# A change to a kernel

A Trainium2 kernel in Tile for eight cores. Each change is traced through the code before it is run; then its result is given, and at the end why.

## The inputs

From the reference program:

~~~python
kernel_name = 'mk_seq_preln_d2_jaxref_r4_ba83b3'
~~~

The reference program's inputs, by name, type and shape, before any split over the cores:

~~~text
L0_attn_x: bfloat16 [8, 512, 256]
L0_attn_Wq: bfloat16 [256, 256]
L0_attn_Aq: bfloat16 [256, 8]
L0_attn_Bq: bfloat16 [8, 256]
L0_attn_Wk: bfloat16 [256, 256]
L0_attn_Ak: bfloat16 [256, 8]
L0_attn_Bk: bfloat16 [8, 256]
L0_attn_Wv: bfloat16 [256, 256]
L0_attn_Av: bfloat16 [256, 8]
L0_attn_Bv: bfloat16 [8, 256]
L0_attn_Wp: bfloat16 [256, 256]
L0_ffn_gate_w: bfloat16 [8, 256]
L0_ffn_gate_bank: bfloat16 [8, 256, 512]
L0_ffn_up_bank: bfloat16 [8, 256, 512]
L0_ffn_down_bank: bfloat16 [8, 512, 256]
L1_attn_W_in: bfloat16 [3072, 256]
L1_attn_b_in: bfloat16 [3072]
L1_attn_W_out: bfloat16 [256, 1024]
L1_attn_b_out: bfloat16 [256]
L1_ffn_w_gate: bfloat16 [704, 256]
L1_ffn_w_up: bfloat16 [704, 256]
L1_ffn_w_down: bfloat16 [256, 704]
~~~

## The kernel

This version passes the check below.

~~~python
import numpy as np
from concourse import mybir
F32 = mybir.dt.float32
BF16 = mybir.dt.bfloat16
AF = mybir.ActivationFunctionType
ALU = mybir.AluOpType
AX = mybir.AxisListType
U16 = mybir.dt.uint16
T = 512
NT = 4
D = 256
GR = 128
Z_LO, Z_HI = 1e-25, 1e25
NE, NO = 8, 3
NSLOT = GR * (NE + NO)
ALL8 = ("core_a", "core_b", "hbm")
def input_shard_spec():
    return {
        "L0_attn_x": (ALL8, None, None),
        "L1_attn_W_in": (ALL8, None),
        "L1_attn_W_out": (None, ALL8),
        "L1_ffn_w_gate": (ALL8, None),
        "L1_ffn_w_up": (ALL8, None),
        "L1_ffn_w_down": (ALL8, None),
    }
def _bf16_split(v, n):
    import ml_dtypes
    parts, rest = [], np.asarray(v, np.float64)
    for _ in range(n):
        p = rest.astype(np.float32).astype(ml_dtypes.bfloat16)
        parts.append(p)
        rest = rest - p.astype(np.float64)
    return parts
def _consts():
    import ml_dtypes
    bf = ml_dtypes.bfloat16
    start = 2.0 ** (-(2.0 ** (-(np.log2(16) - 3))))
    slopes = np.array([start * start**i for i in range(16)])
    kaug = np.zeros((128, 4, T), bf)
    qaug = np.zeros((128, 1), np.float32)
    j = np.arange(T)
    for h in range(16):
        g, p = divmod(h, 4)
        parts = _bf16_split(-slopes[h] * j, 3)
        for r in range(3):
            kaug[32 * p + 16 + r, g, :] = parts[r]
    for p in range(4):
        qaug[32 * p + 16 : 32 * p + 19, 0] = 1.0
    f = np.arange(32, dtype=np.float32) / 31.0
    theta = (10000.0**f).astype(np.float32)
    pos = np.arange(T, dtype=np.float32)[None, :] / theta[:, None]
    cos = np.tile(np.cos(pos), (4, 1)).astype(bf)
    sn = np.sin(pos)
    sin = np.concatenate([sn, -sn, sn, -sn], 0).astype(bf)
    ident = np.eye(128).astype(bf)
    mask = (np.arange(128)[None, :] >= np.arange(128)[:, None]).astype(bf)
    tri = (np.arange(128)[None, :] > np.arange(128)[:, None]).astype(bf)
    identf = np.eye(128).astype(np.float32)
    mneg = np.where(np.arange(128)[None, :] > np.arange(128)[:, None], -1e30, 0.0).astype(bf)
    iota = np.tile(np.arange(GR * NE, dtype=np.uint16)[None, :], (128, 1))
    pidx = (np.arange(128)[:, None] + 128 * np.arange(NE)[None, :]).astype(np.float32)
    low = np.zeros((8, 8), np.float32)
    low[np.arange(8)[:, None] > np.arange(8)[None, :]] = 1.0
    sml = np.zeros((128, 88), np.float32)
    sml[:, 0:8] = np.arange(8, 0, -1)
    sml[:, 8:16] = GR * np.arange(8)
    sml[:, 16:80] = low.reshape(1, 64)
    sml[:, 80:88] = np.arange(8)
    cbf = np.concatenate([ident, mask, tri, mneg], 1)
    cs = np.concatenate([cos, sin], 1)
    cf = np.concatenate([qaug, pidx, sml, np.full((128, 4), -0.5, np.float32)], 1)
    return dict(cbf=cbf, cs=cs, cf=cf, identf=identf, iota=iota, kaug=kaug)
def kernel(tc, ins, outs):
    nc = tc.nc
    C = {k: nc.inline_tensor(v, name="cst_" + k) for k, v in _consts().items()}
    with tc.sbuf_pool(name="flags", bufs=1) as FP:
        rcs = FP.tile([128, 2, NT, 16], F32, name="rcs")
        flags = FP.tile([1, 8, 16], BF16, name="flags")
        bad = FP.tile([1, 1], F32, name="bad")
        badi = FP.tile([1, 1], mybir.dt.int32, name="badi")
        _body(tc, ins, outs[0], C, (rcs, flags, FP))
        nc.vector.tensor_reduce(out=bad[:], in_=flags[:].rearrange("p r f -> p (r f)"), axis=AX.X, op=ALU.max)
        nc.vector.tensor_copy(out=badi[:], in_=bad[:])
        rv = nc.values_load(badi[0:1, 0:1], min_val=0, max_val=1)
        with tc.If(rv > 0):
            _body(tc, ins, outs[0], C, None)
def _body(tc, ins, out, C, guard):
    import contextlib
    from concourse import bass
    nc = tc.nc
    with contextlib.ExitStack() as es:
        P1 = es.enter_context(tc.sbuf_pool(name="p1", bufs=1))
        W2 = es.enter_context(tc.sbuf_pool(name="w2", bufs=2))
        W4 = es.enter_context(tc.sbuf_pool(name="w4", bufs=5))
        PB = es.enter_context(tc.psum_pool(name="pb", bufs=2))
        PS = es.enter_context(tc.psum_pool(name="ps", bufs=1))
        p0cm = tc.sbuf_pool(name="p0", bufs=1)
        P0 = p0cm.__enter__()
        def big(dt=F32, n=1024):
            return PB.tile([128, n], dt, name="pbig", tag="pbig")
        flip = [0]
        def small(shape=(128, 512), dt=F32, tag="C"):
            if tag == "C":
                flip[0] ^= 1
                tag = "C%d" % flip[0]
            return PS.tile(list(shape), dt, name="ps" + tag, tag=tag)
        def cload(name, shape, dt, eng, pool=P1):
            t = pool.tile(shape, dt, name="c_" + name)
            eng.dma_start(out=t[:], in_=C[name][:])
            return t
        def sync_dep(a, b):
            tc.add_manual_dep(a.ins, b.ins.name, mybir.DependencyInfo(mybir.DependencyClass.Sync, mybir.DependencyReason.DATA), reason="order")
        warm = P0.tile([128, 1], F32, name="warm")
        nc.gpsimd.memset(warm[:], 1.0)
        nc.gpsimd.tensor_tensor(out=warm[:], in0=warm[:], in1=warm[:], op=ALU.pow)
        cbf = P1.tile([128, 4, 128], BF16, name="cbf")
        nc.scalar.dma_start(out=cbf[:].rearrange("p a b -> p (a b)"), in_=C["cbf"][:])
        ident, mask, tri, mneg = (cbf[:, i, :] for i in range(4))
        xb = P0.tile([128, NT, D], BF16, name="xb")
        nc.sync.dma_start(out=xb[:], in_=ins["L0_attn_x"][0].rearrange("(t p) d -> p t d", p=128))
        wnat = {n: P0.tile([128, 2, D], BF16, name="wnat" + n) for n in "qkv"}
        anat = P0.tile([128, 3, 2, 8], BF16, name="anat")
        bnat = P0.tile([8, 3, D], BF16, name="bnat")
        def ldw(n, eng):
            eng.dma_start(out=wnat[n][:], in_=ins["L0_attn_W" + n][:, :].rearrange("(c p) d -> p c d", p=128))
        def lda(n, eng):
            eng.dma_start(out=anat[:, "qkv".index(n)], in_=ins["L0_attn_A" + n][:, :].rearrange("(c p) r -> p c r", p=128))
            eng.dma_start(out=bnat[:, "qkv".index(n)], in_=ins["L0_attn_B" + n][:, :])
        ldw("q", nc.scalar)
        lda("q", nc.sync)
        lda("k", nc.sync)
        ldw("k", nc.sync)
        lda("v", nc.scalar)
        ldw("v", nc.scalar)
        cf = P1.tile([128, 101], F32, name="cf")
        nc.sync.dma_start(out=cf[:], in_=C["cf"][:])
        qaug, pidx, sml, mhalf = cf[:, 0:1], cf[:, 1:9], cf[:, 9:97], cf[:, 97:101]
        kaug = cload("kaug", [128, 4, T], BF16, nc.sync, P0)
        wp = P0.tile([128, 2, D], BF16, name="wp")
        nc.sync.dma_start(out=wp[:], in_=ins["L0_attn_Wp"][:, :].rearrange("(c p) d -> p c d", p=128))
        gw = P0.tile([8, D], BF16, name="gw")
        nc.sync.dma_start(out=gw[:], in_=ins["L0_ffn_gate_w"][:, :])
        win_s = P0.tile([128, 3, D], BF16, name="win_s")
        nc.sync.dma_start(out=win_s[:], in_=ins["L1_attn_W_in"][:, :].rearrange("(c p) d -> p c d", p=128))
        wo_s = P0.tile([128, 2, 128], BF16, name="wo_s")
        nc.sync.dma_start(out=wo_s[:], in_=ins["L1_attn_W_out"][:, :].rearrange("(c p) d -> p c d", p=128))
        NF = 512 + 704
        fw = P0.tile([88, NF], BF16, name="fw")
        bqk = P1.tile([24, 128], BF16, name="bqk")
        bo = P1.tile([1, D], BF16, name="bo")
        cs = P1.tile([128, 2 * T], BF16, name="cs")
        bT = P1.tile([128, 16], F32, name="bT")
        bvT = P1.tile([128, 8], BF16, name="bvT")
        crow = P1.tile([1, D], BF16, name="crow")
        cosT, sinT = cs[:, 0:T], cs[:, T : 2 * T]
        ones = P1.tile([128, 128], BF16, name="ones")
        nc.vector.memset(ones[:], 1.0)
        gball = P1.tile([128, 8, 2, 512], BF16, name="gball", tag="m0")
        uball = P1.tile([128, 8, 2, 512], BF16, name="uball", tag="m1")
        dball = P1.tile([128, 8, 4, D], BF16, name="dball", tag="m2")
        x = P1.tile([128, NT, D], F32, name="x")
        def ln_tile(t, tag):
            st = W2.tile([128, 6], F32, name="st", tag="st" + tag)
            mv = W2.tile([128, 2], F32, name="mv", tag="mv" + tag)
            nc.vector.bn_stats(out=st[:], in_=x[:, t, :])
            nc.vector.bn_aggr(out=mv[:], in_=st[:])
            rs = W2.tile([128, 1], F32, name="rs", tag="rs" + tag)
            nc.vector.tensor_scalar_add(rs[:], mv[:, 1:2], 1e-5)
            rstd = W2.tile([128, 1], F32, name="rstd", tag="rstd" + tag)
            nc.gpsimd.tensor_tensor(out=rstd[:], in0=rs[:], in1=mhalf[:, 0:1], op=ALU.pow)
            return mv, rstd
        def normalize(dst, t, tag, src=None):
            mv, rstd = ln_tile(t, tag)
            return nc.vector.tensor_scalar(out=dst, in0=x[:, t, :] if src is None else src, scalar1=mv[:, 0:1], scalar2=rstd[:, 0:1], op0=ALU.subtract, op1=ALU.mult)
        def transposed(dst, src, eng, tag="C"):
            pt = small((128, 2, 128), BF16, tag)
            for c in range(2):
                nc.tensor.transpose(pt[:, c, :], src[:, c * 128 : c * 128 + 128], ident)
            if eng is nc.scalar:
                return nc.scalar.copy(out=dst, in_=pt[:])
            return eng.tensor_copy(out=dst, in_=pt[:])
        wqk = {n: P0.tile([128, 2, 16, 32], BF16, name="wT" + n) for n in "qk"}
        for n in "qk":
            nc.gpsimd.memset(wqk[n][:], 0.0)
        wvT = P0.tile([128, 2, D], BF16, name="wTv")
        xn = P0.tile([128, NT, D], BF16, name="xn", tag="xn")
        xT0 = P0.tile([128, 2, T], BF16, name="xT", tag="xT")
        st = P0.tile([128, NT, 6], F32, name="st0")
        mv = P0.tile([128, NT, 2], F32, name="mv0")
        rs = P0.tile([128, NT], F32, name="rs0")
        rstd = P0.tile([128, NT], F32, name="rstd0")
        for t in range(NT):
            nc.vector.bn_stats(out=st[:, t, :], in_=xb[:, t, :])
        for t in range(NT):
            nc.vector.bn_aggr(out=mv[:, t, :], in_=st[:, t, :])
        nc.vector.tensor_scalar_add(rs[:], mv[:, :, 1], 1e-5)
        nc.gpsimd.tensor_tensor(out=rstd[:], in0=rs[:], in1=mhalf, op=ALU.pow)
        va = P0.tile([128, NT, 16, 17], BF16, name="va")
        nc.gpsimd.memset(va[:], 1.0)
        aT = P0.tile([8, 3, D], BF16, name="aT")
        pa = small((8, 3, D), BF16)
        for n in range(3):
            for c in range(2):
                nc.tensor.transpose(pa[:, n, c * 128 : (c + 1) * 128], anat[:, n, c, :], ident)
        nc.vector.tensor_scalar_mul(aT[:], pa[:], 2.0)
        for ni, n in enumerate("qkv"):
            pw = small((128, 2, D), tag="AB"[ni] if ni < 2 else "C")
            for kc in range(2):
                for oc in range(2):
                    nc.tensor.matmul(pw[:, kc, oc * 128 : oc * 128 + 128], lhsT=wnat[n][:, oc, kc * 128 : kc * 128 + 128], rhs=ident, start=kc + oc == 0, stop=False)
            for kc in range(2):
                nc.tensor.matmul(pw[:, kc, :], lhsT=bnat[:, ni, kc * 128 : kc * 128 + 128], rhs=aT[:, ni, :], start=False, stop=kc == 1)
            if n == "v":
                nc.scalar.copy(out=wvT[:], in_=pw[:])
            else:
                for kc in range(2):
                    (nc.scalar.copy if kc else nc.vector.tensor_copy)(out=wqk[n][:, kc, :, 0:16], in_=pw[:, kc, :].rearrange("p (h e) -> p h e", e=16))
        for t in range(NT):
            nc.vector.tensor_scalar(out=xn[:, t, :], in0=xb[:, t, :], scalar1=mv[:, t, 0:1], scalar2=rstd[:, t : t + 1], op0=ALU.subtract, op1=ALU.mult)
            last = transposed(xT0[:, :, t * 128 : t * 128 + 128], xn[:, t, :], nc.scalar if t % 2 else nc.vector)
        def rcp(layer, t, h, n):
            if guard is None:
                return W2.tile([128, n], F32, name="rc%d" % n)[:]
            return guard[0][:, layer, t, h : h + n]
        NPAIR = (4, 2, 1, 1)
        def attn_tile(t, score, score_nat, pv, scale, mask_eng):
            w = (t + 1) * 128
            if guard is None:
                for pr in range(8):
                    for i in range(2):
                        ps = big()
                        score_nat(ps[:, 0:w], i, pr)
                        nc.tensor.matmul(ps[:, t * 128 : w], lhsT=ident, rhs=mneg, start=False, stop=True)
                        nm = W2.tile([128, 1], F32, name="nm")
                        nc.vector.tensor_reduce(out=nm[:], in_=ps[:, 0:w], axis=AX.X, op=ALU.max)
                        nc.vector.tensor_scalar_mul(nm[:], nm[:], -scale)
                        pn = W4.tile([128, 2, 512], BF16, name="pn", tag="pt")
                        nc.scalar.activation(out=pn[:, 0, 0:w], in_=ps[:, 0:w], func=AF.Exp, scale=scale, bias=nm[:, 0:1])
                        pT = small((128, 4, 128), BF16)
                        for kb in range(t + 1):
                            nc.tensor.transpose(pT[:, kb, :], pn[:, 0, kb * 128 : kb * 128 + 128], ident)
                        nc.vector.tensor_copy(out=pn[:, 1, 0:w], in_=pT[:, 0 : t + 1, :].rearrange("p k q -> p (k q)"))
                        pv(pr, i, [(kb, pn[:, 1, kb * 128 : kb * 128 + 128]) for kb in range(t + 1)])
                return
            for u in range(8 // NPAIR[t]):
                prs = range(u * NPAIR[t], (u + 1) * NPAIR[t])
                ps = big()
                for pi, pr in enumerate(prs):
                    for kb in range(t + 1):
                        for i in range(2):
                            o = i * 512 + pi * w + kb * 128
                            pm = mask_eng is None and kb == t
                            if pm:
                                nc.tensor.matmul(ps[:, o : o + 128], lhsT=mneg, rhs=ident, start=True, stop=False)
                            score(ps[:, o : o + 128], i, pr, kb, not pm)
                pt = W4.tile([128, 2, 512], BF16, name="pt", tag="pt")
                tot = NPAIR[t] * w
                nc.scalar.activation(out=pt[:, :, 0:tot], in_=ps[:].rearrange("p (i n) -> p i n", i=2)[:, :, 0:tot], func=AF.Exp, scale=scale)
                if mask_eng is not None:
                    dg = pt[:, :, 0:tot].rearrange("p i (a n) -> p i a n", n=w)[:, :, :, t * 128 : w]
                    mb = mask.unsqueeze(1).unsqueeze(1).broadcast_to([128, 2, NPAIR[t], 128])
                    mask_eng.tensor_tensor(out=dg, in0=dg, in1=mb, op=ALU.mult)
                for pi, pr in enumerate(prs):
                    for i in range(2):
                        pv(pr, i, [(kb, pt[:, i, pi * w + kb * 128 : pi * w + kb * 128 + 128]) for kb in range(t + 1)])
        qT = P0.tile([128, 4, T], BF16, name="qT")
        kT = P0.tile([128, 4, T], BF16, name="kT")
        for g in range(4):
            pq = small()
            for kc in range(2):
                nc.tensor.matmul(pq[:], lhsT=wqk["q"][:, kc, 4 * g : 4 * g + 4, :].rearrange("p h e -> p (h e)"), rhs=xT0[:, kc, :], start=kc == 0, stop=kc == 1)
            nc.scalar.activation(out=qT[:, g, :], in_=pq[:], func=AF.Identity, bias=qaug[:, 0:1], scale=0.25)
            pk = small()
            for kc in range(2):
                nc.tensor.matmul(pk[:], lhsT=wqk["k"][:, kc, 4 * g : 4 * g + 4, :].rearrange("p h e -> p (h e)"), rhs=xT0[:, kc, :], start=kc == 0, stop=kc == 1)
            nc.vector.tensor_tensor(out=kT[:, g, :], in0=pk[:], in1=kaug[:, g, :], op=ALU.add)
        for t in range(NT):
            pv_ = small((128, D))
            for kc in range(2):
                nc.tensor.matmul(pv_[:], lhsT=xT0[:, kc, t * 128 : t * 128 + 128], rhs=wvT[:, kc, :], start=kc == 0, stop=kc == 1)
            nc.vector.tensor_copy(out=va[:, t, :, 0:16], in_=pv_[:].rearrange("p (h e) -> p h e", e=16))
        wpT = P0.tile([128, 2, D], BF16, name="wpT")
        pp = small((128, 2, D), BF16)
        for g in range(2):
            for c in range(2):
                nc.tensor.transpose(pp[:, g, c * 128 : c * 128 + 128], wp[:, c, g * 128 : g * 128 + 128], ident)
        nc.scalar.copy(out=wpT[:], in_=pp[:])
        gwT = P1.tile([128, 2, 8], BF16, name="gwT")
        pg = small((128, 2, 8), BF16)
        for c in range(2):
            nc.tensor.transpose(pg[:, c, :], gw[:, c * 128 : c * 128 + 128], ident[0:8, 0:8])
        nc.vector.tensor_copy(out=gwT[:], in_=pg[:])
        nc.gpsimd.tensor_copy(out=x[:], in_=xb[:])
        nc.gpsimd.memset(fw[:, 512:1216], 1.0)
        def after(i_):
            sync_dep(i_, last)
        identf = P0.tile([128, 128], F32, name="identf")
        iota = P0.tile([128, GR * NE], U16, name="iota")
        after(nc.sync.dma_start(out=identf[:], in_=C["identf"][:]))
        after(nc.sync.dma_start(out=iota[:], in_=C["iota"][:]))
        for e in range(0, 8, 2):
            for d_, nm in ((gball, "gate"), (uball, "up"), (dball, "down")):
                after(nc.sync.dma_start(out=d_[:, e : e + 2], in_=ins["L0_ffn_%s_bank" % nm][e : e + 2].rearrange("e (c p) h -> p e c h", p=128)))
        after(nc.sync.dma_start(out=fw[:, 0:256], in_=ins["L1_ffn_w_gate"][:, :]))
        after(nc.sync.dma_start(out=fw[:, 256:512], in_=ins["L1_ffn_w_up"][:, :]))
        after(nc.sync.dma_start(out=fw[0:32, 512:1216], in_=ins["L1_ffn_w_down"][:, :]))
        after(nc.sync.dma_start(out=cs[:], in_=C["cs"][:]))
        after(nc.sync.dma_start(out=bqk[:], in_=ins["L1_attn_b_in"][:].rearrange("(c p) -> c p", p=128)))
        after(nc.sync.dma_start(out=bo[:], in_=ins["L1_attn_b_out"][:].unsqueeze(0)))
        pay_a = [P0.tile([128, 384], BF16, name="pay_a%d" % kc) for kc in range(2)]
        pay_o = P0.tile([128, D], BF16, name="pay_o")
        pay_g = P0.tile([128, 2, 2, 88], BF16, name="pay_g")
        pay_d = P0.tile([88, 8, 32], BF16, name="pay_d")
        ev_a = [P1.tile([128, 8, 384], BF16, name="ev_a%d" % kc) for kc in range(2)]
        ev_o = P1.tile([128, 8, D], BF16, name="ev_o")
        ev_g = P1.tile([128, 8, 2, 2, 88], BF16, name="ev_g")
        ev_d = P1.tile([88, 8, 8, 32], BF16, name="ev_d")
        def quant(dst, src, parts, ncol, pool, tag, meng, segs, gate):
            nb = ncol // 16
            blk = lambda a: a.rearrange("p (b e) -> p b e", e=16)
            sc = pool.tile([parts, nb], F32, name="qsc", tag=tag + "sc")
            sync_dep(nc.vector.tensor_reduce(out=sc[:], in_=blk(src), axis=AX.X, op=ALU.max, apply_absolute_value=True), gate)
            nc.vector.tensor_scalar(out=sc[:], in0=sc[:], scalar1=1.0 / 6.0, scalar2=1e-12, op0=ALU.mult, op1=ALU.max)
            ri = pool.tile([parts, nb], F32, name="qri", tag=tag + "ri")
            nc.vector.reciprocal(ri[:], sc[:])
            nc.vector.tensor_scalar(out=ri[:], in0=ri[:], scalar1=1.0 - 2.0**-22, scalar2=None, op0=ALU.mult)
            xs = pool.tile([parts, ncol], F32, name="qx", tag=tag + "x")
            meng.tensor_tensor(out=blk(xs[:]), in0=blk(src), in1=ri[:].unsqueeze(2).broadcast_to([parts, nb, 16]), op=ALU.mult)
            cc = pool.tile([parts, ncol], F32, name="qc", tag=tag + "c")
            nc.scalar.activation(out=cc[:], in_=xs[:], func=AF.Abs, scale=float(2**22))
            xr = pool.tile([parts, ncol], F32, name="qr", tag=tag + "r")
            nc.vector.scalar_tensor_tensor(out=xr[:], in0=cc[:], scalar=float(2**22), in1=xs[:], op0=ALU.max, op1=ALU.add)
            nc.vector.scalar_tensor_tensor(out=xs[:], in0=cc[:], scalar=float(2**22), in1=xr[:], op0=ALU.max, op1=ALU.subtract, reverse1=True)
            b0 = 0
            for n_ in segs:
                sb_ = slice(b0, b0 + n_)
                meng.tensor_tensor(out=dst[:, b0 * 16 : b0 * 16 + n_ * 16].rearrange("p (e b) -> p b e", b=n_), in0=blk(xs[:])[:, sb_], in1=sc[:, sb_].unsqueeze(2).broadcast_to([parts, n_, 16]), op=ALU.mult)
                b0 += n_
        def fquant(dst, src, nb, tag, meng):
            n = nb * 16
            eb = lambda a: a.rearrange("p (e b) -> p e b", b=nb)
            bc = lambda a: a.unsqueeze(1).broadcast_to([128, 16, nb])
            am = F3.tile([128, nb], F32, name="am", tag=tag + "am")
            nc.vector.tensor_reduce(out=am[:], in_=src.rearrange("p (e b) -> p b e", b=nb), axis=AX.X, op=ALU.max, apply_absolute_value=True)
            sc = F3.tile([128, nb], BF16, name="sc", tag=tag + "sc")
            nc.vector.tensor_scalar(out=sc[:], in0=am[:], scalar1=1.0 / 6.0, scalar2=1e-12, op0=ALU.mult, op1=ALU.max)
            ri = F3.tile([128, nb], BF16, name="ri", tag=tag + "ri")
            with nc.allow_low_precision("block scales in bf16"):
                nc.vector.reciprocal(ri[:], sc[:])
            xs = F3.tile([128, n], BF16, name="xs", tag=tag + "xs")
            nc.vector.tensor_tensor(out=eb(xs[:]), in0=eb(src), in1=bc(ri[:]), op=ALU.mult)
            cu = F3.tile([128, n], U16, name="cu", tag=tag + "cu")
            nc.vector.tensor_scalar(out=cu[:], in0=xs[:].bitcast(U16), scalar1=0x7F80, scalar2=0x0040, op0=ALU.bitwise_and, op1=ALU.bitwise_or)
            nc.vector.tensor_scalar(out=cu[:], in0=cu[:], scalar1=float(0x3FC0), scalar2=float(0x300), op0=ALU.max, op1=ALU.add)
            cb_ = cu[:].bitcast(BF16)
            nc.vector.tensor_tensor(out=xs[:], in0=xs[:], in1=cb_, op=ALU.add)
            nc.vector.tensor_tensor(out=xs[:], in0=xs[:], in1=cb_, op=ALU.subtract)
            meng.tensor_tensor(out=eb(dst), in0=eb(xs[:]), in1=bc(sc[:]), op=ALU.mult)
        def prep_attn_weights():
            for kc in range(2):
                pw = small((128, 384), BF16, "B")
                for c in range(3):
                    nc.tensor.transpose(pw[:, c * 128 : c * 128 + 128], win_s[:, c, kc * 128 : kc * 128 + 128], ident)
                nc.vector.tensor_copy(out=pay_a[kc][:], in_=pw[:])
            pw = small((128, D), BF16, "B")
            for c in range(2):
                nc.tensor.transpose(pw[:, c * 128 : c * 128 + 128], wo_s[:, c, :], ident)
            nc.vector.tensor_copy(out=pay_o[:], in_=pw[:])
            with tc.collective(replica_groups=[list(range(8))], shared_outs=[ev_a[0][:], ev_a[1][:], ev_o[:]], sems=1) as cc:
                (recv,) = cc.sems
                for dst, src in ((ev_a[0][:], pay_a[0][:]), (ev_a[1][:], pay_a[1][:]), (ev_o[:], pay_o[:])):
                    cc.remote_dma_broadcast_einops(dst, src, remote_sem=recv, repeat="R p f -> S p R f")
                cc.wait_inc(recv, 48, acquire=[ev_a[0][:], ev_a[1][:], ev_o[:]])
        def prep_ffn_weights(routed):
            fq = P0.tile([88, NF], BF16, name="fq")
            quant(fq[:], fw[:], 88, NF, P0, "wq", nc.gpsimd, (16, 16, 44), routed)
            pw = small((128, 4, 88), BF16, "B")
            for m in range(2):
                for kc in range(2):
                    nc.tensor.transpose(pw[:, 2 * m + kc, :], fq[:, m * 256 + kc * 128 : m * 256 + kc * 128 + 128], ident[0:88, 0:88])
            nc.vector.tensor_copy(out=pay_g[:].rearrange("p m c f -> p (m c) f"), in_=pw[:])
            pw = small((88, 8, 32), BF16, "B")
            for c in range(8):
                nc.tensor.transpose(pw[:, c, :], fq[0:32, 512 + c * 88 : 512 + c * 88 + 88], ident[0:32, 0:32])
            nc.vector.tensor_copy(out=pay_d[:], in_=pw[:])
            with tc.collective(replica_groups=[list(range(8))], shared_outs=[ev_g[:], ev_d[:]], sems=1) as cc:
                (recv,) = cc.sems
                fl = lambda t, s: t[:].rearrange(s)
                cc.remote_dma_broadcast_einops(fl(ev_g, "p r m c f -> p r (m c f)"), fl(pay_g, "p m c f -> p (m c f)"), remote_sem=recv, repeat="R p f -> S p R f")
                cc.remote_dma_broadcast_einops(fl(ev_d, "p r m c -> p r (m c)"), fl(pay_d, "p m c -> p (m c)"), remote_sem=recv, repeat="R p f -> S p R f")
                cc.wait_inc(recv, 32, acquire=[ev_g[:], ev_d[:]])
        xT1 = P0.tile([128, 2, T], BF16, name="xT1", tag="xT1")
        xn1 = P0.tile([128, NT, D], BF16, name="xn1", tag="xn1")
        pl = P0.tile([128, NT, 8], F32, name="lg")
        ots = []
        for t in range(NT):
            po = small((128, 16, 17), tag="A")
            def score(ap, i, pr, kb, first, t=t):
                g, p = pr % 4, 32 * (2 * (pr // 4) + i)
                nc.tensor.matmul(ap, lhsT=kT[p : p + 32, g, kb * 128 : kb * 128 + 128], rhs=qT[p : p + 32, g, t * 128 : t * 128 + 128], start=True, stop=True)
            def score_nat(ap, i, pr, t=t):
                g, p = pr % 4, 32 * (2 * (pr // 4) + i)
                nc.tensor.matmul(ap, lhsT=qT[p : p + 32, g, t * 128 : t * 128 + 128], rhs=kT[p : p + 32, g, 0 : (t + 1) * 128], start=True, stop=False)
            def pv(pr, i, blocks, po=po):
                h = 4 * (pr % 4) + 2 * (pr // 4) + i
                for kb, b in blocks:
                    nc.tensor.matmul(po[:, h, :], lhsT=b, rhs=va[:, kb, h, :], start=kb == 0, stop=kb == len(blocks) - 1)
            attn_tile(t, score, score_nat, pv, 1.0, nc.vector)
            rc = rcp(0, t, 0, 16)
            nc.vector.reciprocal(rc, po[:, :, 16])
            ot = W4.tile([128, D], BF16, name="ot", tag="ot0")
            ots.append(ot)
            nc.vector.tensor_tensor(out=ot[:].rearrange("p (h e) -> p h e", e=16), in0=po[:, :, 0:16], in1=rc.unsqueeze(2).broadcast_to([128, 16, 16]), op=ALU.mult)
        for t in range(NT):
            ot = ots[t]
            oT = W2.tile([128, 2, 128], BF16, name="oT")
            transposed(oT[:], ot[:], nc.vector)
            py = small((128, D))
            for c in range(2):
                nc.tensor.matmul(py[:], lhsT=oT[:, c, :], rhs=wpT[:, c, :], start=c == 0, stop=c == 1)
            nc.vector.tensor_tensor(out=x[:, t, :], in0=x[:, t, :], in1=py[:], op=ALU.add)
            normalize(xn1[:, t, :], t, "b")
            transposed(xT1[:, :, t * 128 : t * 128 + 128], xn1[:, t, :], nc.vector)
            pg = small((128, 8))
            for kc in range(2):
                nc.tensor.matmul(pg[:], lhsT=xT1[:, kc, t * 128 : t * 128 + 128], rhs=gwT[:, kc, :], start=kc == 0, stop=kc == 1)
            nc.vector.tensor_copy(out=pl[:, t, :], in_=pg[:])
        prep_attn_weights()
        b48 = lambda a: a.unsqueeze(2).broadcast_to([128, NT, 8])
        mx = P1.tile([128, NT], F32, name="mx")
        wt = P1.tile([128, NT, 8], F32, name="wt")
        oh = P1.tile([128, NT, 8], BF16, name="oh")
        nc.vector.tensor_reduce(out=mx[:], in_=pl[:], axis=AX.X, op=ALU.max)
        nc.vector.tensor_tensor(out=wt[:], in0=pl[:], in1=b48(mx[:]), op=ALU.is_ge)
        nc.vector.tensor_tensor(out=wt[:], in0=wt[:], in1=sml[:, 0:8].unsqueeze(1).broadcast_to([128, NT, 8]), op=ALU.mult)
        nc.vector.tensor_reduce(out=mx[:], in_=wt[:], axis=AX.X, op=ALU.max)
        nc.vector.tensor_tensor(out=oh[:], in0=wt[:], in1=b48(mx[:]), op=ALU.is_equal)
        pr_ = small((128, NT, 8))
        for t in range(NT):
            for j in range(t + 1):
                nc.tensor.matmul(pr_[:, t, :], lhsT=(tri if j == t else ones[:]), rhs=oh[:, j, :], start=j == 0, stop=j == t)
        pc = small((128, 8))
        for j in range(NT):
            nc.tensor.matmul(pc[:], lhsT=ones[:], rhs=oh[:, j, :], start=j == 0, stop=j == NT - 1)
        bt8 = lambda a: a.unsqueeze(1).broadcast_to([128, NT, 8])
        gm = P0.tile([128, NT, NSLOT], BF16, name="gm")
        xg = P0.tile([128, 2, NSLOT], BF16, name="xg")
        gt = P0.tile([128, NE + NO, T], BF16, name="gt")
        y = P0.tile([128, NE + NO, D], BF16, name="y")
        def select(sv):
            nc.vector.tensor_tensor(out=sv[:], in0=sv[:], in1=oh[:], op=ALU.mult)
            slot = P0.tile([128, NT], F32, name="slot%d" % len(slots))
            nc.vector.tensor_reduce(out=slot[:], in_=sv[:], axis=AX.X, op=ALU.add)
            slots.append(slot)
            return slot
        def gather(slot, i0, s0, n):
            for t in range(NT):
                last_ = nc.vector.tensor_scalar(out=gm[:, t, s0 : s0 + n], in0=iota[:, i0 : i0 + n], scalar1=slot[:, t : t + 1], scalar2=None, op0=ALU.is_equal)
            for kc in range(2):
                pgt = small((128, n))
                for t in range(NT):
                    nc.tensor.matmul(pgt[:], lhsT=xn1[:, t, kc * 128 : kc * 128 + 128], rhs=gm[:, t, s0 : s0 + n], start=t == 0, stop=t == NT - 1)
                nc.scalar.copy(out=xg[:, kc, s0 : s0 + n], in_=pgt[:])
            return last_
        def slot_rows(slot, i):
            psl = small()
            for t in range(NT):
                nc.tensor.matmul(psl[:, t * 128 : t * 128 + 128], lhsT=slot[:, t : t + 1].broadcast_to([128, 128]), rhs=identf[:], start=True, stop=True)
            srow = P0.tile([128, T], U16, name="srow%d" % i)
            nc.scalar.copy(out=srow[:], in_=psl[:])
            return srow
        slots = []
        sv = P0.tile([128, NT, 8], F32, name="sv")
        over = P0.tile([128, NT, 8], F32, name="over")
        nc.vector.tensor_scalar(out=over[:], in0=pr_[:], scalar1=float(GR), scalar2=4096.0, op0=ALU.is_ge, op1=ALU.mult)
        nc.vector.tensor_tensor(out=sv[:], in0=pr_[:], in1=bt8(sml[:, 8:16]), op=ALU.add)
        nc.vector.tensor_tensor(out=sv[:], in0=sv[:], in1=over[:], op=ALU.add)
        slot1 = select(sv)
        gather(slot1, 0, 0, 512)
        ntl = P0.tile([128, 8], F32, name="ntl")
        nc.vector.tensor_scalar(out=ntl[:], in0=pc[:], scalar1=1.0 / GR, scalar2=(GR - 1.0) / GR - 0.5 + 0.5 / GR, op0=ALU.mult, op1=ALU.add)
        rank = P0.tile([128, NT, 8], F32, name="rank")
        nc.vector.tensor_copy(out=rank[:], in_=pr_[:])
        routed = gather(slot1, 512, 512, 512)
        nc.vector.tensor_scalar(out=ntl[:], in0=ntl[:], scalar1=float(2**23), scalar2=-float(2**23), op0=ALU.add, op1=ALU.add)
        nc.vector.tensor_scalar(out=ntl[:], in0=ntl[:], scalar1=-1.0, scalar2=0.0, op0=ALU.add, op1=ALU.max)
        pre = P0.tile([128, 8, 8], F32, name="pre")
        nc.vector.tensor_tensor(out=pre[:], in0=ntl[:].unsqueeze(1).broadcast_to([128, 8, 8]), in1=sml[:, 16:80].rearrange("p (a b) -> p a b", a=8), op=ALU.mult)
        st8 = P0.tile([128, 8], F32, name="st8")
        nc.vector.tensor_reduce(out=st8[:], in_=pre[:], axis=AX.X, op=ALU.add)
        inc = P0.tile([1, 8], F32, name="inc")
        nc.vector.tensor_tensor(out=inc[:], in0=st8[0:1, :], in1=ntl[0:1, :], op=ALU.add)
        cmp_ = P0.tile([1, NO, 8], F32, name="cmp")
        nc.vector.tensor_tensor(out=cmp_[:], in0=inc[:].unsqueeze(1).broadcast_to([1, NO, 8]), in1=sml[0:1, 80 : 80 + NO].unsqueeze(2).broadcast_to([1, NO, 8]), op=ALU.is_le)
        eid = P0.tile([1, NO], F32, name="eid")
        nc.vector.tensor_reduce(out=eid[:], in_=cmp_[:], axis=AX.X, op=ALU.add)
        eidi = P0.tile([1, NO], mybir.dt.int32, name="eidi")
        nc.vector.tensor_scalar(out=eidi[:], in0=eid[:], scalar1=7.0, scalar2=1024.0, op0=ALU.min, op1=ALU.mult)
        nc.vector.tensor_scalar(out=st8[:], in0=st8[:], scalar1=float(GR), scalar2=float(-GR), op0=ALU.mult, op1=ALU.add)
        nc.vector.tensor_scalar(out=over[:], in0=over[:], scalar1=-1.0, scalar2=4096.0, op0=ALU.mult, op1=ALU.add)
        nc.vector.tensor_tensor(out=rank[:], in0=rank[:], in1=over[:], op=ALU.add)
        nc.vector.tensor_tensor(out=rank[:], in0=rank[:], in1=bt8(st8[:]), op=ALU.add)
        slot2 = select(rank)
        gather(slot2, 0, GR * NE, GR * NO)
        srow1 = slot_rows(slot1, 1)
        srow2 = slot_rows(slot2, 2)
        gbf = gball[:].rearrange("p e c h -> p (e c h)")
        ubf = uball[:].rearrange("p e c h -> p (e c h)")
        dbf = dball[:].rearrange("p e c h -> p (e c h)")
        pX = [small((128, 2, D)) for _ in range(2)]
        if flip[0]:
            pX.reverse()
        def scatter(j):
            for t in range(NT):
                nc.tensor.matmul(pX[t // 2][:, t % 2, :], lhsT=gt[:, j, t * 128 : t * 128 + 128], rhs=y[:, j, :], start=j == 0 and t % 2 == 0, stop=j == NE + NO - 1 and t % 2 == 1)
        for j in range(NE + NO):
            pa = big()
            if j < NE:
                for hc in range(4):
                    for m, wb in ((0, gball), (1, uball)):
                        o = m * 512 + hc * 128
                        for kc in range(2):
                            nc.tensor.matmul(pa[:, o : o + 128], lhsT=wb[:, j, kc, hc * 128 : hc * 128 + 128], rhs=xg[:, kc, j * GR : j * GR + GR], start=kc == 0, stop=kc == 1)
            else:
                off = nc.tensor.value_load(eidi[0:1, j - NE : j - NE + 1], min_val=0, max_val=7 * 1024)
                for m, wb in ((0, gbf), (1, ubf)):
                    for kc in range(2):
                        nc.tensor.matmul(pa[:, m * 512 : m * 512 + 512], lhsT=xg[:, kc, j * GR : j * GR + GR], rhs=wb[:, bass.ds(off + kc * 512, 512)], start=kc == 0, stop=kc == 1)
            sl = W2.tile([128, 512], BF16, name="sl")
            nc.scalar.activation(out=sl[:], in_=pa[:, 0:512], func=AF.Silu)
            hT = W2.tile([128, 4, 128], BF16, name="hT")
            hg = hT if j < NE else W2.tile([128, 4, 128], BF16, name="hg")
            nc.vector.tensor_tensor(out=hg[:].rearrange("p c s -> p (c s)"), in0=sl[:], in1=pa[:, 512:1024], op=ALU.mult)
            if j >= NE:
                ph = small((128, 4, 128), BF16, "B")
                for c in range(4):
                    nc.tensor.transpose(ph[:, c, :], hg[:, c, :], ident)
                nc.vector.tensor_copy(out=hT[:], in_=ph[:])
            nc.vector.tensor_scalar(out=gt[:, j, :], in0=(srow1 if j < NE else srow2)[:], scalar1=pidx[:, j % NE : j % NE + 1], scalar2=None, op0=ALU.is_equal)
            py = small((128, D), tag="AB"[j % 2] if j < NE else "A")
            for c in range(4):
                nc.tensor.matmul(py[:], lhsT=hT[:, c, :], rhs=dball[:, j, c, :] if j < NE else dbf[:, bass.ds(off + c * 256, 256)], start=c == 0, stop=c == 3)
            nc.scalar.copy(out=y[:, j, :], in_=py[:])
            if j >= 1:
                scatter(j - 1)
            if j == 7:
                prep_ffn_weights(routed)
        scatter(NE + NO - 1)
        for t in range(NT):
            nc.vector.tensor_tensor(out=x[:, t, :], in0=x[:, t, :], in1=pX[t // 2][:, t % 2, :], op=ALU.add)
        pb_ = small((128, 24), BF16, "B")
        nc.tensor.transpose(pb_[:], bqk[:], ident[0:24, 0:24])
        nc.vector.tensor_copy(out=bT[:], in_=pb_[:, 0:16])
        nc.vector.tensor_copy(out=bvT[:], in_=pb_[:, 16:24])
        pcr = small((1, D), tag="B")
        for c in range(8):
            nc.tensor.matmul(pcr[:], lhsT=bvT[:, c : c + 1], rhs=ev_o[:, c, :], start=c == 0, stop=c == 7)
        nc.vector.tensor_tensor(out=crow[:], in0=pcr[:], in1=bo[:], op=ALU.add)
        p0cm.__exit__(None, None, None)
        L1 = es.enter_context(tc.sbuf_pool(name="l1", bufs=1, reuse_waits="tile"))
        L4 = es.enter_context(tc.sbuf_pool(name="l4", bufs=4, reuse_waits="tile"))
        L2 = es.enter_context(tc.sbuf_pool(name="l2", bufs=2, reuse_waits="tile"))
        F3 = es.enter_context(tc.sbuf_pool(name="f3", bufs=3, reuse_waits="tile"))
        evf = [ev_a[kc][:].rearrange("p r f -> p (r f)") for kc in range(2)]
        qk = P1.tile([128, 16, T], BF16, name="qk", tag="m0")
        sw = P1.tile([128, 16, T], BF16, name="sw", tag="m1")
        rk = P1.tile([128, 8, T], BF16, name="rk", tag="m2")
        rq = L1.tile([128, 2, 8, T], BF16, name="rq")
        vt = L1.tile([128, NT, 16, 65], BF16, name="vt")
        nc.scalar.copy(out=vt[:, :, :, 64:65].rearrange("p t h o -> p (t h o)"), in_=ones[:, 0:64])
        ob = L1.tile([128, NT, D], BF16, name="ob")
        xT2 = L1.tile([128, 2, T], BF16, name="xT2")
        st = L1.tile([128, NT, 6], F32, name="st2")
        mv = L1.tile([128, NT, 2], F32, name="mv2")
        rs = L1.tile([128, NT], F32, name="rs2")
        rstd = L1.tile([128, NT], F32, name="rstd2")
        xn2 = L1.tile([128, NT, D], BF16, name="xn2")
        for t in range(NT):
            nc.vector.bn_stats(out=st[:, t, :], in_=x[:, t, :])
        for t in range(NT):
            nc.vector.bn_aggr(out=mv[:, t, :], in_=st[:, t, :])
        nc.vector.tensor_scalar_add(rs[:], mv[:, :, 1], 1e-5)
        nc.gpsimd.tensor_tensor(out=rstd[:], in0=rs[:], in1=mhalf, op=ALU.pow)
        for t in range(NT):
            nc.vector.tensor_scalar(out=xn2[:, t, :], in0=x[:, t, :], scalar1=mv[:, t, 0:1], scalar2=rstd[:, t : t + 1], op0=ALU.subtract, op1=ALU.mult)
            transposed(xT2[:, :, t * 128 : t * 128 + 128], xn2[:, t, :], nc.scalar)
        for i in range(2):
            nc.gpsimd.memset(rq[64 * (1 - i) : 64 * (1 - i) + 64, i], 0.0)
        tags = ["B", "C0", "C1"]
        n_ = 0
        adds = []
        def rope_add():
            g, t1 = adds.pop(0)
            for i in range(2):
                hp = slice(64 * i, 64 * i + 64)
                nc.vector.tensor_tensor(out=rq[hp, i, 2 * g : 2 * g + 2], in0=t1[hp, 0:2], in1=sw[hp, 4 * g : 4 * g + 2], op=ALU.add)
            nc.gpsimd.tensor_tensor(out=rk[:, 2 * g : 2 * g + 2], in0=t1[:, 2:4], in1=sw[:, 4 * g + 2 : 4 * g + 4], op=ALU.add)
        for g in range(4):
            for s_, cc_ in enumerate((2 * g, 2 * g + 1, 8 + 2 * g, 9 + 2 * g)):
                pq = PS.tile([128, T], F32, name="pq", tag=tags[n_ % 3])
                n_ += 1
                for kc in range(2):
                    nc.tensor.matmul(pq[:], lhsT=evf[kc][:, cc_ * 128 : cc_ * 128 + 128], rhs=xT2[:, kc, :], start=kc == 0, stop=kc == 1)
                nc.scalar.activation(out=qk[:, 4 * g + s_, :], in_=pq[:], func=AF.Identity, bias=bT[:, cc_ : cc_ + 1])
            gs = slice(4 * g, 4 * g + 4)
            t1 = L2.tile([128, 4, T], BF16, name="t1")
            t2 = L2.tile([128, 4, T], BF16, name="t2")
            cb = cosT.unsqueeze(1).broadcast_to([128, 4, T])
            sb = sinT.unsqueeze(1).broadcast_to([128, 4, T])
            nc.vector.tensor_tensor(out=t2[:], in0=qk[:, gs], in1=cb, op=ALU.mult)
            nc.vector.tensor_tensor(out=t1[:], in0=qk[:, gs], in1=sb, op=ALU.mult)
            for blk in range(4):
                src = (blk ^ 1) * 32
                nc.sync.dma_start(out=sw[blk * 32 : blk * 32 + 32, gs], in_=t2[src : src + 32])
            adds.append((g, t1))
            if g:
                rope_add()
        rope_add()
        for t in range(NT):
            for hf in range(2):
                pv_ = PS.tile([128, T], F32, name="pv_", tag=tags[n_ % 3])
                n_ += 1
                for kc in range(2):
                    nc.tensor.matmul(pv_[:], lhsT=xT2[:, kc, t * 128 : t * 128 + 128], rhs=evf[kc][:, 2048 + hf * 512 : 2048 + hf * 512 + 512], start=kc == 0, stop=kc == 1)
                nc.scalar.copy(out=vt[:, t, hf * 8 : hf * 8 + 8, 0:64], in_=pv_[:].rearrange("p (h e) -> p h e", e=64))
        def attend(t):
            ot = L4.tile([128, 1024], BF16, name="ot1")
            cur = {}
            def score(ap, i, pr, kb, first):
                nc.tensor.matmul(ap, lhsT=rk[:, pr, kb * 128 : kb * 128 + 128], rhs=rq[:, i, pr, t * 128 : t * 128 + 128], start=first, stop=True)
            def score_nat(ap, i, pr):
                nc.tensor.matmul(ap, lhsT=rq[:, i, pr, t * 128 : t * 128 + 128], rhs=rk[:, pr, 0 : (t + 1) * 128], start=True, stop=False)
            def pv(pr, i, blocks):
                h = 2 * pr + i
                if h % 4 == 0:
                    cur["po"] = small((128, 4, 65), tag="A")
                po = cur["po"]
                for kb, b in blocks:
                    nc.tensor.matmul(po[:, h % 4, :], lhsT=b, rhs=vt[:, kb, h, :], start=kb == 0, stop=kb == len(blocks) - 1)
                if h % 4 == 3:
                    rc = rcp(1, t, h - 3, 4)
                    nc.vector.reciprocal(rc, po[:, :, 64])
                    nc.vector.tensor_tensor(out=ot[:, (h - 3) * 64 : (h + 1) * 64].rearrange("p (h e) -> p h e", e=64), in0=po[:, :, 0:64], in1=rc.unsqueeze(2).broadcast_to([128, 4, 64]), op=ALU.mult)
            attn_tile(t, score, score_nat, pv, 0.125, None)
            return ot
        def ffn(t, ot):
            X = ("C0", "C1", "C0", "A")[t]
            late = t >= 2
            def evac(dst, src):
                if late:
                    nc.scalar.copy(out=dst, in_=src)
                else:
                    nc.vector.tensor_copy(out=dst, in_=src)
            pt = small((128, 8, 128), BF16, X)
            for c in range(8):
                nc.tensor.transpose(pt[:, c, :], ot[:, c * 128 : c * 128 + 128], ident)
            oT = F3.tile([128, 8, 128], BF16, name="oT1")
            evac(oT[:], pt[:])
            py = small((128, D), tag=X)
            for c in range(8):
                nc.tensor.matmul(py[:], lhsT=oT[:, c, :], rhs=ev_o[:, c, :], start=c == 0, stop=False)
            nc.tensor.matmul(py[:], lhsT=ones[0:1, :], rhs=crow[:], start=False, stop=True)
            nc.vector.tensor_tensor(out=x[:, t, :], in0=x[:, t, :], in1=py[:], op=ALU.add)
            xn3 = F3.tile([128, D], BF16, name="xnf")
            normalize(xn3[:].rearrange("p (e b) -> p b e", b=16), t, "d", x[:, t, :].rearrange("p (b e) -> p b e", e=16))
            xq = F3.tile([128, D], BF16, name="xq")
            fquant(xq[:], xn3[:], 16, "fx", nc.vector)
            xqT = F3.tile([128, 2, 128], BF16, name="xqT")
            transposed(xqT[:], xq[:], nc.scalar if late else nc.vector, X)
            h = F3.tile([128, 704], BF16, name="h")
            if late:
                up = F3.tile([128, 704], BF16, name="up")
            for hf in range(4):
                tag = X if hf % 2 == 0 else "B"
                pa = big() if t == 3 and hf % 2 else small((128, 512), tag=tag)
                for m in range(2):
                    for kc in range(2):
                        nc.tensor.matmul(pa[:, m * 176 : m * 176 + 176], lhsT=xqT[:, kc, :], rhs=ev_g[:, hf * 2 : hf * 2 + 2, m, kc, :], start=kc == 0, stop=kc == 1)
                be = lambda a: a.rearrange("p (b e) -> p b e", e=16)
                hv = h[:].rearrange("p (e b) -> p b e", b=44)[:, hf * 11 : hf * 11 + 11, :]
                if late:
                    nc.scalar.activation(out=hv, in_=be(pa[:, 0:176]), func=AF.Silu)
                    nc.scalar.copy(out=up[:].rearrange("p (e b) -> p b e", b=44)[:, hf * 11 : hf * 11 + 11, :], in_=be(pa[:, 176:352]))
                else:
                    sg = F3.tile([128, 176], F32, name="sg")
                    nc.scalar.activation(out=sg[:], in_=pa[:, 0:176], func=AF.Tanh, scale=0.5)
                    nc.vector.scalar_tensor_tensor(out=sg[:], in0=sg[:], scalar=1.0, in1=pa[:, 0:176], op0=ALU.add, op1=ALU.mult)
                    nc.vector.scalar_tensor_tensor(out=hv, in0=be(sg[:]), scalar=0.5, in1=be(pa[:, 176:352]), op0=ALU.mult, op1=ALU.mult)
            if late:
                nc.vector.tensor_tensor(out=h[:], in0=h[:], in1=up[:], op=ALU.mult)
            hq = F3.tile([128, 704], BF16, name="hq")
            fquant(hq[:], h[:], 44, "fh", nc.vector)
            pt = small((88, 8, 128), BF16, X)
            for c in range(8):
                nc.tensor.transpose(pt[:, c, :], hq[:, c * 88 : c * 88 + 88], ident)
            hqT = F3.tile([88, 8, 128], BF16, name="hqT")
            evac(hqT[:], pt[:])
            py = small((128, D), tag=X)
            for c in range(8):
                nc.tensor.matmul(py[:], lhsT=hqT[:, c, :], rhs=ev_d[:, :, c, :], start=c == 0, stop=c == 7)
            nc.vector.tensor_tensor(out=ob[:, t, :], in0=x[:, t, :], in1=py[:], op=ALU.add)
        ots = [attend(0), attend(1)]
        ffn(0, ots[0])
        ots.append(attend(2))
        ffn(1, ots[1])
        ots.append(attend(3))
        if guard is not None:
            rcs, flags, FP = guard
            rf = rcs[:].rearrange("p l t h -> p (l t h)")
            lo = FP.tile([128, 128], F32, name="lo")
            nc.vector.tensor_scalar(out=lo[:], in0=rf, scalar1=Z_LO, scalar2=None, op0=ALU.is_ge)
            nc.vector.scalar_tensor_tensor(out=lo[:], in0=rf, scalar=Z_HI, in1=lo[:], op0=ALU.is_le, op1=ALU.mult)
            okr = FP.tile([128, 1], F32, name="okr")
            nc.vector.tensor_reduce(out=okr[:], in_=lo[:], axis=AX.X, op=ALU.min)
            okb = FP.tile([128, 1], BF16, name="okb")
            nc.vector.tensor_copy(out=okb[:], in_=okr[:])
            pk_ = big()[0:1, 0:16]
            nc.tensor.matmul(pk_, lhsT=okb[:], rhs=ones[:, 0:16], start=True, stop=True)
            mybad = FP.tile([1, 16], BF16, name="mybad")
            nc.vector.tensor_scalar(out=mybad[:], in0=pk_, scalar1=127.5, scalar2=None, op0=ALU.is_lt)
        ffn(2, ots[2])
        ffn(3, ots[3])
        every = P1.tile([128, NT, 8, D], BF16, name="every", tag="m1")
        shared = [every[:]]
        if guard is not None:
            shared.append(guard[1][:])
        with tc.collective(replica_groups=[list(range(8))], shared_outs=shared, sems=NT + 1) as cc:
            for t in range(NT):
                cc.remote_dma_broadcast_einops(every[:, t], ob[:, t, :], remote_sem=cc.sems[t], repeat="R p f -> S p R f")
                cc.wait_inc(cc.sems[t], 16, acquire=[every[:, t]])
                trig = cc.last_trigger
                if t == 0 and guard is not None:
                    n_ = cc.remote_dma_broadcast_einops(flags[:], mybad[:], remote_sem=cc.sems[NT], repeat="R p f -> S p R f")
                    cc.wait_inc(cc.sems[NT], n_, acquire=[flags[:]])
        for t in range(NT):
            st_ = (nc.sync if t % 2 else nc.scalar).dma_start(out=out[:, t * 128 : t * 128 + 128, :].rearrange("r p d -> p r d"), in_=every[:, t])
            if t == 2:
                sync_dep(st_, trig)
~~~

## The check

Each version is built for the chip and then run in the instruction-level simulator with its race detector on. The run must end, and the outputs must be finite and agree with the reference within bounds. A version can fail by a data race, a semaphore race, a deadlock, NaN or inf, wrong values, a read of memory that it has not written, or a refusal by the build. The simulator fills memory that was never written with NaN and refuses most reads of bytes that still belong to an earlier tile. Tile gives a tile its slot at its first write; tiles of one tag take their slots in the order in which the code first writes them, while other ready work may be reordered; a deadlock over slots is found when the kernel is built.

## Change 1, to the kernel above

~~~diff
--- before.py
+++ after.py
@@ -633,7 +633,7 @@
             def pv(pr, i, blocks):
                 h = 2 * pr + i
                 if h % 4 == 0:
-                    cur["po"] = small((128, 4, 65), tag="A")
+                    cur["po"] = small((128, 4, 65), tag=("A", "C1")[h // 4 % 2])
                 po = cur["po"]
                 for kb, b in blocks:
                     nc.tensor.matmul(po[:, h % 4, :], lhsT=b, rhs=vt[:, kb, h, :], start=kb == 0, stop=kb == len(blocks) - 1)
@@ -644,7 +644,7 @@
             attn_tile(t, score, score_nat, pv, 0.125, None)
             return ot
         def ffn(t, ot):
-            X = ("C0", "C1", "C0", "A")[t]
+            X = ("C0", "B", "C0", "A")[t]
             late = t >= 2
             def evac(dst, src):
                 if late:
@@ -671,8 +671,8 @@
             if late:
                 up = F3.tile([128, 704], BF16, name="up")
             for hf in range(4):
-                tag = X if hf % 2 == 0 else "B"
-                pa = big() if t == 3 and hf % 2 else small((128, 512), tag=tag)
+                odd = hf % 2 and late
+                pa = big() if odd and t == 3 else small((128, 512), tag="B" if odd else X)
                 for m in range(2):
                     for kc in range(2):
                         nc.tensor.matmul(pa[:, m * 176 : m * 176 + 176], lhsT=xqT[:, kc, :], rhs=ev_g[:, hf * 2 : hf * 2 + 2, m, kc, :], start=kc == 0, stop=kc == 1)
~~~

### Trace

1. The hunks in order.
 - Hunk 1: `cur["po"]` in layer 1's `pv` moves from tag A for every group of four heads to A or C1 by `h // 4 % 2`. It touches PSUM tags A and C1.
 - Hunk 2: `X` for t=1 changes from "C1" to "B".
 - Hunk 3: the gate/up tile takes B only when `odd`, which needs `late`; otherwise it takes `X`. For t=3 odd halves still use `big()`.

2. PSUM space. `PS` has bufs=1 and tags A, B, C0, C1, so four banks. `PB` has bufs=2 with 1024 fp32, which is 4 KiB or two banks each, so four more. The total is eight before and after. The new tile on C1 is 4*65*4 = 1040 bytes, inside one 2 KiB bank. No new tag appears, so space closes.

3. Hunk 3 values. For t=0, `late` is False, so `odd` is 0 or False, and all four `pa` use C0. For t=1 all four use B. For t=2, hf 0 and 2 use C0 while hf 1 and 3 use B. For t=3, hf 0 and 2 use A while hf 1 and 3 use `big()`. The shape (128, 512) fp32 is exactly one bank, and reads stop at column 352.

4. Hunk 2: does `ffn` for t=1 ever hold two B tiles at once? Its sequence is `pt`, `py`, the transposed tile, four `pa`, `pt`, `py`. Each is read out into SBUF or `x` before the next is needed: `evac(oT[:], pt[:])` precedes the `py` matmuls, and `pa` is read by Tanh and the two `scalar_tensor_tensor` before the next half. A chain over one slot is serial but acyclic.

5. Hunk 1 in the guarded body. The fast path of `attn_tile` allocates only `big()` for scores. For t=0, `NPAIR[0]` is 4, so u=0 covers pairs 0..3: h=0..3 go to A, h=4..7 to C1. u=1 gives h=8..11 on A and h=12..15 on C1. Does anything else on C1 get first written between h=4 and h=7? No `small()` call with tag "C" stands in the fast path, and `ffn` now uses C0, B and A. Each po is released by its reciprocal and multiply after h%4==3. This path closes without a cycle.

6. Hunk 1 in the second body. `kernel` also builds `_body(tc, ins, outs[0], C, None)` under `tc.If(rv > 0)`, so its instructions are scheduled whether or not the branch is taken. There `attn_tile` takes the `guard is None` branch, with per-head work: `pT = small((128, 4, 128), BF16)`, transposes into it, a copy to `pn[:, 1, ...]`, then `pv(pr, i, ...)`. The default tag is "C", and `flip[0] ^= 1` makes successive pT tiles alternate C0 and C1. Does that meet the po on C1?

7. Running attend(0) by hand there. h=0..3: po sits on A, pT alternates C0/C1, each released after its copy. h=4: its pT is copied out, then `pv` asks for po on C1 and the matmul for h=4 first writes it. That po stays live until `nc.vector.reciprocal(rc, po[:, :, 64])` and the following multiply, reached only at `h % 4 == 3`, that is h=7.
 Heads 5 and 6 take one pT each, and the two tags differ, so one of them is C1 whichever parity `flip` has. Its first write, the `nc.tensor.transpose(pT[:, kb, :], ...)`, needs the only C1 slot.

8. Following the cycle. The transpose waits for po's release. The release waits for all accessors of po, including this head's PV matmul into `po[:, h % 4, :]` and the multiply after h=7. That matmul's lhsT is `pn[:, 1, ...]`, which is copied from pT, which the blocked transpose must write. Reordering cannot help: po at h=4 precedes that pT in C1's order, and the pT precedes the PV matmul by data. Before the change po sat on A, which pT never uses.

9. Remaining check: layer 0 in the unguarded body keeps `po` on tag "A", so its pT tiles on C0/C1 do not collide. The added C1 use adds no operand that breaks an engine rule.

10. Weighing: the guarded path looks sound, but the rescue body holds a slot cycle on C1, certain for either parity and on every schedule. It should be met while the kernel is being built, before any value or race could show. The forecast is a deadlock over slots.

Verdict before the run: it deadlocks (chance of passing: 3 in 100).

### Result

The version deadlocked.

~~~text
concourse.bass_interp.DeadlockException: Deadlock detected!
Tile psC1_4852 (needed by I-4853, InstMatmult from kernel.py::241) is waiting for a slot of tag 'C1' of pool 'ps' (bufs=1); all of that tag's slots are held by psC1_4830.
Tile pn_4914 (needed by I-4915, InstActivation from kernel.py::238) is waiting for a slot of tag 'pt' of pool 'w4' (bufs=5); all of that tag's slots are held by pn_4850, pn_4862, pn_4877, pn_4890, pn_4902.
Tile pbig_4936 (needed by I-4937, InstMatmult from kernel.py::632) is waiting for a slot of tag 'pbig' (without tag= or offset=, a tile's tag is its name) of pool 'pb' (bufs=2); all of that tag's slots are held by pbig_4908, pbig_4923.
If the tiles on a line above must be live at the same time, raise bufs= for their tag or give some of them another tag.
Core 0, ins I-4854, InstTensorCopy from kernel.py::242 deadlocked waiting for instruction I-4853, InstMatmult from kernel.py::241 to complete in instruction I-4854
Core 0, ins I-4855, InstMatmult from kernel.py::639 deadlocked waiting for instruction I-4854, InstTensorCopy from kernel.py::242 to complete in instruction I-4855
Core 0, ins I-4867, InstMatmult from kernel.py::639 deadlocked waiting for instruction I-4855, InstMatmult from kernel.py::639 to start in instruction I-4867
Core 0, ins I-4869, InstReciprocal from kernel.py::642 deadlocked waiting for instruction I-4867, InstMatmult from kernel.py::639 to complete in instruction I-4869
Core 0, ins I-4869, InstReciprocal from kernel.py::642 deadlocked waiting for instruction I-4855, InstMatmult from kernel.py::639 to complete in instruction I-4869
Core 0, ins I-4870, InstTensorTensor from kernel.py::643 deadlocked waiting for instruction I-4867, InstMatmult from kernel.py::639 to complete in instruction I-4870
Core 0, ins I-4870, InstTensorTensor from kernel.py::643 deadlocked waiting for instruction I-4869, InstReciprocal from kernel.py::642 to complete in instruction I-4870
[cut]
~~~

## Trying a fix

Steps 7 and 8 found it: psC1_4830 is the po, psC1_4852 the pT of line 241's transpose; 4853, 4854, 4855, 4867 and 4869 are their chain. The repair must keep po off C0/C1 in the body without guard; guarded po need not move.

~~~diff
--- before.py
+++ after.py
@@ -634,5 +634,5 @@
                 h = 2 * pr + i
                 if h % 4 == 0:
-                    cur["po"] = small((128, 4, 65), tag=("A", "C1")[h // 4 % 2])
+                    cur["po"] = small((128, 4, 65), tag="C1" if guard is not None and h // 4 % 2 else "A")
                 po = cur["po"]
                 for kb, b in blocks:
~~~

Without guard every po returns to tag A, so pT on C0 or C1 never waits for an open group. With guard the fast path makes no pT, and po alternates A and C1 while ffn keeps its new banks. No tag or bank is added. The remaining risk is a cycle on B in ffn(1), but each B tile is read out without needing a later one. Layer 0 is untouched, so a pass is expected. Chance of passing: 93 in 100.

The patched version passed the check.

The patched version passes, so the slot cycle on C1 is gone and no second fault stood behind it in the check; it was not run on a chip. The patch cures the fault. It gives up the A/C1 alternation of `po` in the fallback body only. "The repair must keep po off C0/C1" is too strong: giving `pT` tag B in the `guard is None` branch would also part the two tiles.

## Why change 1 failed

A tile's first write waits until every access to the tile holding its tag's only slot is done, so no access to the holder may depend on the waiting tile. The rule comes from Tile's slots: reordering other ready work cannot add one. Before the change `po` was on A, which `pT` never took. The build stops while the instructions are being ordered, so no program exists and nothing reaches a chip.

The trace in hindsight. Steps 6 to 8 decided it, by carrying the new C1 accumulator into the body under `tc.If`. The parity left open in step 7 is settled by the ids: the blocked `pT` belongs to the third head of its group, so h=5 took C0 and h=6 C1. Step 5's finding that the fast path has no cycle was not shown by the failing run; the patched version keeps that allocation and the changed banks of `ffn`, and it builds and passes. No step leaned on unseen lines.

To carry over. When a long-lived PSUM accumulator moves to another single-slot tag, check every body that shares its code, the rarely taken fallback included, for a tile of that tag first written between the accumulator's first write and its last read. It is a deadlock when an access to the accumulator that is still to come depends on that tile.
